# Start-up clearing of the stacked q and k operands: the shared helper split into three fills, the parity-0 fills spread over the Vector and GpSimd engines, and the semaphores that publish them

A Trainium2 kernel in raw Bass, reviewed for correctness before it was run.

## The reference

~~~python
import numpy as np
import jax
import jax.numpy as jnp
def _softmax(x, axis=-1):
    return jax.nn.softmax(x, axis=axis)
def _gelu(x):
    return jax.nn.gelu(x, approximate=True)
def _silu(x):
    return jax.nn.silu(x)
def _sigmoid(x):
    return jax.nn.sigmoid(x)
def _layernorm(x, axis=-1, eps=1e-05):
    m = jnp.mean(x, axis=axis, keepdims=True)
    v = jnp.var(x, axis=axis, keepdims=True)
    return (x - m) / jnp.sqrt(v + eps)
def _scatter_add(tgt, idx, src, axis=0):
    return tgt.at[idx].add(src)
def _segment_sum(src, seg, n):
    return jax.ops.segment_sum(src, seg, n)
kernel_name = 'mk_seq_preln_d1_jaxref_r8_f59ed2'
def setup_inputs(seed: int=0):
    np.random.seed(seed)
    _w = jnp.asarray
    def _L0_attn_setup():
        import jax, jax.numpy as jnp
        import numpy as np
        NUM_HEADS = 16
        def _stablemax3_s(x):
            pos = 1.0 + x * (1.0 + 0.5 * x * (1.0 + x / 3.0))
            neg = 1.0 / (1.0 - x * (1.0 - 0.5 * x * (1.0 - x / 3.0)))
            return jnp.where(x >= 0, pos, neg)
        def stablemax3(logits, axis=-1):
            logits = logits - jnp.max(logits, axis=axis, keepdims=True)
            s = _stablemax3_s(logits)
            return s / jnp.sum(s, axis=axis, keepdims=True)
        key = jax.random.key(seed)
        k1, k2, k3 = jax.random.split(key, 3)
        B, S, D = (2, 256, 128)
        x = jax.random.normal(k1, (B, S, D), dtype=jnp.float32)
        w_qkv = jax.random.normal(k2, (3 * D, D), dtype=jnp.float32) * 0.02
        w_out = jax.random.normal(k3, (D, D), dtype=jnp.float32) * 0.02
        b_out = jnp.zeros((D,), dtype=jnp.float32)
        return {'x': x, 'w_qkv': w_qkv, 'w_out': w_out, 'b_out': b_out}
    _L0_attn_in = _L0_attn_setup()
    def _L0_ffn_setup():
        import jax, jax.numpy as jnp
        import numpy as np
        B, S, D, F, E, K = (4, 256, 128, 512, 4, 2)
        key = jax.random.key(seed)
        k = jax.random.split(key, 6)
        x = jax.random.normal(k[0], (B, S, D), jnp.float32)
        router_w = jax.random.normal(k[1], (D, E), jnp.float32) * D ** (-0.5)
        router_b = jnp.zeros((E,), jnp.float32)
        w1 = jax.random.normal(k[2], (E, D, F), jnp.float32) * 0.02
        w3 = jax.random.normal(k[3], (E, D, F), jnp.float32) * 0.02
        w2 = jax.random.normal(k[4], (E, F, D), jnp.float32) * 0.02
        return {'x': x, 'router_w': router_w, 'router_b': router_b, 'w1': w1, 'w3': w3, 'w2': w2}
    _L0_ffn_in = _L0_ffn_setup()
    _d = {'L0_attn_x': _L0_attn_in['x'], 'L0_attn_w_qkv': _L0_attn_in['w_qkv'], 'L0_attn_w_out': _L0_attn_in['w_out'], 'L0_attn_b_out': _L0_attn_in['b_out'], 'L0_ffn_router_w': _L0_ffn_in['router_w'], 'L0_ffn_router_b': _L0_ffn_in['router_b'], 'L0_ffn_w1': _L0_ffn_in['w1'], 'L0_ffn_w3': _L0_ffn_in['w3'], 'L0_ffn_w2': _L0_ffn_in['w2']}
    _x0 = _d['L0_attn_x']
    _d['L0_attn_x'] = jax.random.normal(jax.random.fold_in(jax.random.key(seed), 1), (32, 256, 128), dtype=_x0.dtype)
    del _x0
    return _d
def reference(L0_attn_x, L0_attn_w_qkv, L0_attn_w_out, L0_attn_b_out, L0_ffn_router_w, L0_ffn_router_b, L0_ffn_w1, L0_ffn_w3, L0_ffn_w2):
    def _L0_attn_ref(x, w_qkv, w_out, b_out):
        import jax, jax.numpy as jnp
        import numpy as np
        NUM_HEADS = 16
        def _stablemax3_s(x):
            pos = 1.0 + x * (1.0 + 0.5 * x * (1.0 + x / 3.0))
            neg = 1.0 / (1.0 - x * (1.0 - 0.5 * x * (1.0 - x / 3.0)))
            return jnp.where(x >= 0, pos, neg)
        def stablemax3(logits, axis=-1):
            logits = logits - jnp.max(logits, axis=axis, keepdims=True)
            s = _stablemax3_s(logits)
            return s / jnp.sum(s, axis=axis, keepdims=True)
        B, S, D = x.shape
        H = NUM_HEADS
        hd = D // H
        scale = hd ** (-0.5)
        qkv = x @ w_qkv.T
        qkv = qkv.reshape(B, S, 3, H, hd)
        qkv = jnp.transpose(qkv, (2, 0, 3, 1, 4))
        q, k, v = (qkv[0], qkv[1], qkv[2])
        attn = jnp.einsum('bhsd,bhtd->bhst', q, k) * scale
        attn = stablemax3(attn, axis=-1)
        out = jnp.einsum('bhst,bhtd->bhsd', attn, v)
        out = jnp.transpose(out, (0, 2, 1, 3)).reshape(B, S, D)
        return out @ w_out.T + b_out
    def _L0_ffn_ref(x, router_w, router_b, w1, w3, w2):
        import jax, jax.numpy as jnp
        import numpy as np
        B, S, D, F, E, K = (4, 256, 128, 512, 4, 2)
        b, s, d = x.shape
        T = b * s
        e = router_w.shape[1]
        xf = x.reshape(T, d)
        logits = xf @ router_w + router_b
        probs = jax.nn.softmax(logits, axis=-1)
        top_p, top_i = jax.lax.top_k(probs, K)
        top_p = top_p / jnp.sum(top_p, axis=-1, keepdims=True)
        gates = jnp.zeros((T, e), xf.dtype).at[jnp.arange(T)[:, None], top_i].add(top_p)
        h = jax.nn.silu(jnp.einsum('td,edf->etf', xf, w1)) * jnp.einsum('td,edf->etf', xf, w3)
        expert_out = jnp.einsum('etf,efd->etd', h, w2)
        out = jnp.einsum('te,etd->td', gates, expert_out)
        return out.reshape(b, s, d)
    x = L0_attn_x
    x = x + _L0_attn_ref(_layernorm(x, axis=-1), L0_attn_w_qkv, L0_attn_w_out, L0_attn_b_out)
    x = x + _L0_ffn_ref(_layernorm(x, axis=-1), L0_ffn_router_w, L0_ffn_router_b, L0_ffn_w1, L0_ffn_w3, L0_ffn_w2)
    return x
_drawn_inputs = setup_inputs
def setup_inputs(seed=0):
    import zlib
    import numpy as np
    out = dict(_drawn_inputs(seed))
    spreads = {'L0_attn_b_out': (0.0, 0.1), 'L0_ffn_router_b': (0.0, 0.8)}
    factors = {'L0_attn_w_qkv': 8.0,
     'L0_attn_w_out': 8.0,
     'L0_ffn_router_w': 8.0,
     'L0_ffn_w1': 6.373,
     'L0_ffn_w3': 6.343,
     'L0_ffn_w2': 6.352}
    for name, (base, spread) in spreads.items():
        noise = np.random.default_rng([zlib.crc32(name.encode()), seed]).standard_normal(out[name].shape)
        drawn = base * np.exp(spread * noise) if base else spread * noise
        out[name] = jnp.asarray(drawn.astype(out[name].dtype))
    for name, factor in factors.items():
        out[name] = (out[name] * factor).astype(out[name].dtype)
    return out
~~~

## The kernel before

This version passed the check below.

Parts that the change does not touch are left out, as marked.

~~~python
import concourse.bass as bass
from concourse import mybir
from contextlib import ExitStack
def attention_then_experts_kernel(nc: bass.Bass, x: bass.AP, w_qkv: bass.AP, w_out: bass.AP, b_out: bass.AP,
                                  router_w: bass.AP, router_b: bass.AP, w1: bass.AP, w3: bass.AP, w2: bass.AP,
                                  out: bass.AP):
    F32 = mybir.dt.float32
    F32R = mybir.dt.float32r
    ALU = mybir.AluOpType
    ACT = mybir.ActivationFunctionType
    AX = mybir.AxisListType
    B, S, D = x.shape
    E, _, F = w1.shape
    H = 16
    HD = D // H
    SCALE = float(HD) ** -0.5
    EPS = 1e-5
    C = S // 128
    G = H // 4
    FB = F // 128
    NB = E * FB
    U = G * C
    MROW = 96
    KROWS = MROW + 2
    UP = NB // 2
    scratch = nc.dram_tensor("qk_scratch", [4, 128, S], F32).ap()
# ... lines 27 to 29 left out
    with ctx:
        def sb(name, shape, dt=F32):
            return ctx.enter_context(nc.sbuf_tensor(name, shape, dt))
        def sem(name):
            return ctx.enter_context(nc.semaphore(name))
# ... lines 35 to 42 left out
        rw_hi = sb("rw_hi", [128, E], F32R)
        rw_lo = sb("rw_lo", [128, E], F32R)
        b_out_all = sb("b_out_all", [128, D])
        router_b_all = sb("router_b_all", [128, E])
        earlier = sb("earlier", [128, E, E])
        x_in = sb("x_in", [128, C, D])
        xn = sb("xn", [128, C, D])
        xn_T = sb("xn_T", [128, S])
        qk = sb("qk", [128, 2 * S])
        qk_split = sb("qk_split", [128, 2, 2 * S], F32R)
        q_stack = [sb(f"q_stack{i}", [128, H, S], F32R) for i in range(2)]
        k_stack = [sb(f"k_stack{i}", [128, H, S], F32R) for i in range(2)]
        v_pad = [sb(f"v_pad{i}", [128, C, H, 32]) for i in range(2)]
        mx = sb("mx", [128, C, H])
        m_split = sb("m_split", [H // 2, 2, S], F32R)
        w_sq = sb("w_sq", [128, 2, 4 * S])
        poly = sb("poly", [128, U, 4 * S])
        o_T = sb("o_T", [128, G, S])
        den_r = sb("den_r", [128, C, H])
        attn = sb("attn", [128, C, D])
        attn_T = sb("attn_T", [128, S])
        x_res = sb("x_res", [128, C, D])
        x_resb = sb("x_resb", [128, C, D])
        y_acc = [sb(f"y_acc{i}", [128, C, D]) for i in range(2)]
        two = sb("two", [128, 1])
        zero = sb("zero", [128, 1])
        stats = sb("stats", [128, 2 * C, 6])
        mean_var = sb("mean_var", [128, 2 * C, 2])
        eps_all = sb("eps_all", [128, 2 * C])
        minus_half = sb("minus_half", [128, 2 * C])
        three_halves = sb("three_halves", [128, 2 * C])
        half_var = sb("half_var", [128, 2 * C])
        var_eps = sb("var_eps", [128, 2 * C])
        ln_var = sb("ln_var", [128, 2 * C])
        rstd0 = sb("rstd0", [128, 2 * C])
        newton = sb("newton", [128, 2 * C])
        rstd = sb("rstd", [128, 2 * C])
        xn2 = sb("xn2", [128, C, D])
        xn2_T = sb("xn2_T", [128, S])
        xn2_hi = sb("xn2_hi", [128, S], F32R)
        xn2_lo = sb("xn2_lo", [128, S], F32R)
        silu_a = sb("silu_a", [128, 2, 2 * S])
        hid = sb("hid", [128, NB, S])
        logits = sb("logits", [128, C, E])
        top_l = sb("top_l", [128, C])
        shifted = sb("shifted", [128, C, E])
        exp_l = sb("exp_l", [128, C, E])
        above = sb("above", [128, C, E, E])
        equal = sb("equal", [128, C, E, E])
        rank = sb("rank", [128, C, E])
        chosen = sb("chosen", [128, C, E])
        chosen_sum = sb("chosen_sum", [128, C])
        chosen_r = sb("chosen_r", [128, C])
        gates = [sb(f"gates{i}", [128, C, E]) for i in range(2)]
        sc = ctx.enter_context(nc.psum_tensor("sc", [128, 2, 4 * S], F32))
        up_a = ctx.enter_context(nc.psum_tensor("up_a", [128, 2 * S], F32))
        up_b = ctx.enter_context(nc.psum_tensor("up_b", [128, 2 * S], F32))
        pv = ctx.enter_context(nc.psum_tensor("pv", [128, 2, S], F32))
        misc = ctx.enter_context(nc.psum_tensor("misc", [128, 512], F32))
        ld_proj = sem("ld_proj")
        ld_bias = sem("ld_bias")
        ld_experts = sem("ld_experts")
        ident_ok = sem("ident_ok")
        consts_ok = sem("consts_ok")
        consts_v = sem("consts_v")
        blank = [sem(f"blank{i}") for i in range(2)]
        split_ok = sem("split_ok")
        wT_full = sem("wT_full")
        proj_ok = sem("proj_ok")
        x_loaded = sem("x_loaded")
        xr_loaded = sem("xr_loaded")
        xres_ok = sem("xres_ok")
        agg_ok = sem("agg_ok")
        var_ok = sem("var_ok")
        lnv_ok = sem("lnv_ok")
        rstd0_ok = sem("rstd0_ok")
        newton_step = sem("newton_step")
        rstd_ok = sem("rstd_ok")
        xn_ok = sem("xn_ok")
        xn2_ok = sem("xn2_ok")
        xnT_full = sem("xnT_full")
        xnT_ok = sem("xnT_ok")
        qk_full = sem("qk_full")
        qk_out = sem("qk_out")
        qk_hi_ok = sem("qk_hi_ok")
        qk_ok = sem("qk_ok")
        v_full = sem("v_full")
        v_ok = sem("v_ok")
        qk_stored = sem("qk_stored")
        stacked = [sem(f"stacked{i}") for i in range(2)]
        s_full = sem("s_full")
        s_used = sem("s_used")
        mT_full = sem("mT_full")
        m_hi_ok = sem("m_hi_ok")
        m_ok = sem("m_ok")
        m_stacked = [[sem(f"m_stacked{h}{i}") for i in range(2)] for h in range(2)]
        w_full = sem("w_full")
        sq_ok = sem("sq_ok")
        poly_ok = sem("poly_ok")
        ln_ok = sem("ln_ok")
        p_ok = sem("p_ok")
        pv_full = sem("pv_full")
        o_ok0 = sem("o_ok0")
        o_ok1 = sem("o_ok1")
        oq_full = sem("oq_full")
        den_ok = sem("den_ok")
        attn_ok = sem("attn_ok")
        attnT_full = sem("attnT_full")
        attnT_ok = sem("attnT_ok")
        res_full = sem("res_full")
        y_ok = sem("y_ok")
        xn2T_full = sem("xn2T_full")
        xn2_out = sem("xn2_out")
        xn2_hi_ok = sem("xn2_hi_ok")
        xn2_lo_ok = sem("xn2_lo_ok")
        lg_full = sem("lg_full")
        lg_ok = sem("lg_ok")
        shift_ok = sem("shift_ok")
        exp_ok = sem("exp_ok")
        top_ok = sem("top_ok")
        compared = sem("compared")
        rank_step = sem("rank_step")
        gates_ok = sem("gates_ok")
        a_full = sem("a_full")
        silu_ok = sem("silu_ok")
        b_full = sem("b_full")
        hid_ok = sem("hid_ok")
        down_full = sem("down_full")
        acc_ok = sem("acc_ok")
        stored = [sem(f"stored{i}") for i in range(2)]
        RANK = 2 + E.bit_length() - 1
        GATE = 4
        def no(i, off):
            return 2 * i + off
        def has(i, off):
            return not isinstance(i, int) or 0 <= no(i, off) < B
        def after(eng, s, count):
            if not isinstance(count, int) or count > 0:
                eng.wait_ge(s, count)
        def pair_count(i, off, each):
            return (i + off // 2 + 1) * each
        def over_batches(eng, half_a, half_b):
            for n in range(-2, 4):
                half_a(n // 2, n % 2)
                half_b(n // 2, n % 2)
            with eng.Fori(2, B // 2 - 1) as i:
                for off in range(2):
                    half_a(i, off)
                    half_b(i, off)
            for n in range(B - 2, B + 2):
                half_a(n // 2, n % 2)
                half_b(n // 2, n % 2)
        def blank_stacks(eng, par):
            eng.memset(q_stack[par][0:MROW].bitcast(F32), 0.0).then_inc(blank[par], 1)
            eng.memset(k_stack[par][0:MROW].bitcast(F32), 0.0).then_inc(blank[par], 1)
            eng.wait_ge(blank[par], 2)
            eng.memset(k_stack[par][MROW:KROWS].bitcast(F32), 1.0).then_inc(blank[par], 1)
            eng.wait_ge(blank[par], 3)
        block = ctx.enter_context(nc.Block())
        @block.sync
        def _(sp):
            sp.dma_start(poly[:, 4, 0:3 * D].rearrange("p (s d) -> p s d", s=3),
                         w_qkv.rearrange("(s o) d -> o s d", s=3)).then_inc(ld_proj, 16)
            sp.dma_start(poly[:, 4, 3 * D:4 * D], w_out).then_inc(ld_proj, 16)
            def other_weights():
                sp.dma_start(b_out_all[:], row_to_all(b_out, D)).then_inc(ld_bias, 16)
                sp.dma_start(router_b_all[:], row_to_all(router_b, E)).then_inc(ld_bias, 16)
                sp.dma_start(rw_raw[:], router_w).then_inc(ld_bias, 16)
                sp.dma_start(poly[:, 0:2, :].rearrange("p a (b f) -> p (a b) f", b=2),
                             w1.rearrange("e d f -> d e f")).then_inc(ld_experts, 16)
                sp.dma_start(poly[:, 2:4, :].rearrange("p a (b f) -> p (a b) f", b=2),
                             w3.rearrange("e d f -> d e f")).then_inc(ld_experts, 16)
                sp.dma_start(w2_sb[:], w2.rearrange("e (c p) d -> p (e c) d", p=128)).then_inc(ld_experts, 16)
            def value(v):
                if not isinstance(v, int):
                    sp.compute_val(v)
                return v
            def address(offset):
                value(offset)
                value(offset * 4)
                return offset
            def batch_at(t, offset):
                return bass.AP(t.tensor, offset, [[D, 128], [128 * D, C], [1, D]])
            def first_half(i, off):
                n = no(i, off)
                par = (off + 1) % 2
                xn_used, x_from, y_from = value(n + 2), address((n + 2) * S * D), address(n * S * D)
                split, scratch_read, w_used = value(n + 2), value(pair_count(i, off, 128)), value(U * n)
                stored_qk, res_used = value(16 * (n + 2)), value(n)
                if has(i, off + 2):
                    after(sp, xn_ok, xn_used)
                    sp.dma_start(x_in[:], batch_at(x, x_from)).then_inc(x_loaded, 16)
                if isinstance(i, int) and n == -2:
                    other_weights()
                if has(i, off + 1):
                    after(sp, qk_ok, split)
                    after(sp, stacked[1 - par], scratch_read)
                    sp.dma_start(scratch.rearrange("a p t -> p a t"),
                                 qk_split[:].rearrange("p a t -> p (a t)").rearrange(
                                     "p (a t) -> p a t", t=S).bitcast(F32)).then_inc(qk_stored, 16)
                    after(sp, w_full, w_used)
                    sp.wait_ge(qk_stored, stored_qk)
                    if isinstance(i, int) and 0 <= n + 1 < 2:
                        sp.wait_ge(blank[par], 3)
                    for stack, parts in ((q_stack, (0, 0, 2, 2)), (k_stack, (1, 3, 1, 3))):
                        for r, part in enumerate(parts):
                            sp.dma_start(stack[par][HD * r:HD * (r + 1), :, :].bitcast(F32),
                                         scratch[part].rearrange("(h d) t -> d h t", d=HD)).then_inc(stacked[par], 16)
                if has(i, off):
                    after(sp, xres_ok, res_used)
                    sp.dma_start(x_res[:], batch_at(x, y_from)).then_inc(xr_loaded, 16)
            def second_half(i, off):
                n = no(i, off)
                m_split_at, added, out_at = [value(2 * (n + 1) + h + 1) for h in range(2)], value(E * C * (n - 1)), address((n - 2) * S * D)
                if has(i, off + 1):
                    par = (off + 1) % 2
                    for h in range(2):
                        heads = slice(h * H // 2, (h + 1) * H // 2)
                        sp.wait_ge(m_ok, m_split_at[h])
                        for a in range(2):
                            sp.dma_start(q_stack[par][MROW + a:MROW + a + 1, heads, :].bitcast(F32),
                                         m_split[:, a, :].bitcast(F32)).then_inc(m_stacked[h][par], 16)
                if has(i, off - 2):
                    par = off % 2
                    sp.wait_ge(acc_ok, added)
                    sp.dma_start(batch_at(out, out_at), y_acc[par][:]).then_inc(stored[par], 16)
            over_batches(sp, first_half, second_half)
            for par in range(2):
                sp.wait_ge(stored[par], 16 * (B // 2))
        @block.gpsimd
        def _(pool):
            nc.gpsimd.memset(ident[:], 0.0).then_inc(consts_ok, 1)
            nc.gpsimd.memset(earlier[:], 1.0).then_inc(consts_ok, 1)
            nc.gpsimd.memset(eps_all[:], EPS)
            nc.gpsimd.memset(minus_half[:], -0.5)
            nc.gpsimd.memset(zero[:], 0.0)
            nc.gpsimd.memset(three_halves[:], 1.5).then_inc(consts_ok, 1)
            pool.wait_ge(consts_ok, 3)
            nc.gpsimd.affine_select(out=ident[:], in_=ident[:], compare_op=ALU.not_equal, fill=1.0, base=0,
                                    pattern=[[-1, 128]], channel_multiplier=1).then_inc(ident_ok, 1)
            nc.gpsimd.affine_select(out=earlier[:], in_=earlier[:], compare_op=ALU.is_ge, fill=0.0, base=-1,
                                    pattern=[[1, E], [-1, E]], channel_multiplier=0).then_inc(consts_ok, 1)
            pool.wait_ge(consts_ok, 4)
            def first_half(i, off):
                if has(i, off + 1):
                    m = no(i, off) + 1
                    pool.wait_ge(qk_out, m + 1)
                    after(pool, qk_stored, 16 * m)
                    nc.gpsimd.tensor_tensor(qk_split[:, 0, :], qk[:], zero[:].to_broadcast([128, 2 * S]), ALU.add).then_inc(qk_hi_ok, 1)
                    pool.wait_ge(qk_hi_ok, m + 1)
                    nc.gpsimd.tensor_tensor(qk_split[:, 1, :], qk[:], qk_split[:, 0, :].bitcast(F32),
                                            ALU.subtract).then_inc(qk_ok, 1)
                if isinstance(i, int) and no(i, off) == -1:
                    blank_stacks(pool, 1)
                if isinstance(i, int) and no(i, off) == 0:
                    pool.wait_ge(ld_bias, 16 * 3)
                if has(i, off):
                    m = no(i, off)
                    pool.wait_ge(xr_loaded, 16 * (m + 1))
                    after(pool, y_ok, C * m)
                    for c in range(C):
                        last = nc.gpsimd.tensor_tensor(x_resb[:, c, :], x_res[:, c, :], b_out_all[:], ALU.add)
                    last.then_inc(xres_ok, 1)
            def second_half(i, off):
                lo, hi = (0 if has(i, off - 1) else C), (2 * C if has(i, off + 2) else C)
                if lo < hi:
                    n = no(i, off)
                    k = n + 2
                    s = slice(lo, hi)
                    pool.wait_ge(agg_ok, k + 1)
                    nc.gpsimd.tensor_tensor(var_eps[:, s], mean_var[:, s, 1], eps_all[:, s], ALU.add).then_inc(var_ok, 1)
                    pool.wait_ge(var_ok, k + 1)
                    nc.gpsimd.tensor_tensor(half_var[:, s], var_eps[:, s], minus_half[:, s],
                                            ALU.mult).then_inc(newton_step, 1)
                    pool.wait_ge(rstd0_ok, k + 1)
                    nc.gpsimd.tensor_tensor(newton[:, s], rstd0[:, s], rstd0[:, s], ALU.mult).then_inc(newton_step, 1)
                    pool.wait_ge(newton_step, 4 * k + 2)
                    nc.gpsimd.tensor_tensor(newton[:, s], newton[:, s], half_var[:, s], ALU.mult).then_inc(newton_step, 1)
                    pool.wait_ge(newton_step, 4 * k + 3)
                    nc.gpsimd.tensor_tensor(newton[:, s], newton[:, s], three_halves[:, s],
                                            ALU.add).then_inc(newton_step, 1)
                    pool.wait_ge(newton_step, 4 * k + 4)
                    if has(i, off - 1):
                        after(pool, xn2T_full, n - 1)
                    if has(i, off + 2):
                        after(pool, xnT_full, n + 2)
                    nc.gpsimd.tensor_tensor(rstd[:, s], rstd0[:, s], newton[:, s], ALU.mult).then_inc(rstd_ok, 1)
                    nc.gpsimd.drain()
                    for t in range(lo, hi):
                        dst, src = ((xn2[:, t, :], y_acc[(off - 1) % 2][:, t, :]) if t < C
                                    else (xn[:, t - C, :], x_in[:, t - C, :]))
                        ins = nc.gpsimd.tensor_scalar(dst, src, mean_var[:, t, 0:1], rstd[:, t:t + 1], ALU.subtract,
                                                      ALU.mult)
                        if t == C - 1:
                            ins.then_inc(xn2_ok, 1)
                        if t == 2 * C - 1:
                            ins.then_inc(xn_ok, 1)
                if has(i, off - 1):
                    m = no(i, off) - 1
                    pool.wait_ge(xn2_out, m + 1)
                    after(pool, b_full, UP * m)
                    after(pool, lg_full, m)
                    nc.gpsimd.tensor_tensor(xn2_hi[:], xn2_T[:], zero[:].to_broadcast([128, S]), ALU.add).then_inc(xn2_hi_ok, 1)
                    pool.wait_ge(xn2_hi_ok, m + 1)
                    nc.gpsimd.tensor_tensor(xn2_lo[:], xn2_T[:], xn2_hi[:].bitcast(F32),
                                            ALU.subtract).then_inc(xn2_lo_ok, 1)
                    m = no(i, off) - 1
                    pool.wait_ge(compared, m + 1)
                    for c in range(C):
                        last = nc.gpsimd.tensor_tensor(equal[:, c], equal[:, c], earlier[:], ALU.mult)
                    last.then_inc(rank_step, 1)
                    pool.wait_ge(rank_step, RANK * m + 1)
                    nc.gpsimd.tensor_tensor(above[:].rearrange("p c i j -> p (c i j)"),
                                            above[:].rearrange("p c i j -> p (c i j)"),
                                            equal[:].rearrange("p c i j -> p (c i j)"),
                                            ALU.add).then_inc(rank_step, 1)
                    j, step = E // 2, 2
                    while j:
                        pool.wait_ge(rank_step, RANK * m + step)
                        dst = above[:, :, :, 0:j] if j > 1 else rank[:].unsqueeze(3)
                        nc.gpsimd.tensor_tensor(dst, above[:, :, :, 0:j], above[:, :, :, j:2 * j],
                                                ALU.add).then_inc(rank_step, 1)
                        j, step = j // 2, step + 1
            over_batches(pool, first_half, second_half)
        @block.scalar
        def _(act):
# ... lines 369 to 412 left out
                    act.wait_ge(poly_ok, U * n + C * (g + 1))
                    nc.scalar.activation(poly[:, C * g:C * (g + 1), :], poly[:, C * g:C * (g + 1), :], ACT.Ln,
                                         bias=two[:]).then_inc(ln_ok, 1)
                def weights_of(g):
                    act.wait_ge(ln_ok, G * n + g + 1)
                    nc.scalar.activation(poly[:, C * g:C * (g + 1), :], poly[:, C * g:C * (g + 1), :], ACT.Exp,
                                         scale=-1.0).then_inc(p_ok, 1)
                if has(i, off):
                    log_of(0)
                if has(i, off):
                    log_of(1)
                lo, hi = (0 if has(i, off - 1) else C), (2 * C if has(i, off + 2) else C)
                if lo < hi:
                    k = n + 2
                    s = slice(lo, hi)
                    act.wait_ge(var_ok, k + 1)
                    nc.scalar.activation(ln_var[:, s], var_eps[:, s], ACT.Ln).then_inc(lnv_ok, 1)
                    act.wait_ge(lnv_ok, k + 1)
                    after(act, rstd_ok, k)
                    nc.scalar.activation(rstd0[:, s], ln_var[:, s], ACT.Exp, scale=-0.5).then_inc(rstd0_ok, 1)
                for g in range(G):
                    if has(i, off):
                        if 0 < g < G - 1:
                            log_of(g + 1)
                        weights_of(g)
                    if g == 1 and has(i, off - 1):
                        m = n - 1
                        act.wait_ge(xn2T_full, m + 1)
                        after(act, xn2_lo_ok, m)
                        nc.scalar.copy(xn2_T[:], misc[:, 0:S]).then_inc(xn2_out, 1)
                if has(i, off - 1):
                    m = n - 1
                    act.wait_ge(shift_ok, m + 1)
                    after(act, gates_ok, GATE * m)
                    nc.scalar.activation(exp_l[:], shifted[:], ACT.Exp).then_inc(exp_ok, 1)
            act.wait_ge(consts_v, 4)
            over_batches(act, first_half, second_half)
        @block.vector
        def _(dve):
            nc.vector.memset(two[:], 2.0).then_inc(consts_v, 1)
            for par in range(2):
                nc.vector.memset(v_pad[par][:], 0.0)
            nc.vector.memset(gates[0][:], 0.0).then_inc(consts_v, 1)
            dve.wait_ge(consts_v, 2)
            for par in range(2):
                nc.vector.memset(v_pad[par][:, :, :, HD], 1.0).then_inc(consts_v, 1)
            dve.wait_ge(wT_full, 1)
            by_part = misc[:].rearrange("p (s d) -> p s d", s=4)
            for part, factor in ((0, 1.0), (1, -SCALE), (2, 1.0), (3, 1.0)):
                nc.vector.tensor_scalar(proj_T[:, part, :], by_part[:, part, :], factor, None,
                                        ALU.mult).then_inc(proj_ok, 1)
            def split_weights(k, hi, lo, raw):
                nc.vector.tensor_copy(hi, raw).then_inc(split_ok, 1)
                dve.wait_ge(split_ok, 2 * k + 1)
                nc.vector.tensor_tensor(lo, raw, hi.bitcast(F32), ALU.subtract).then_inc(split_ok, 1)
            def split_w1():
                dve.wait_ge(ld_experts, 16 * 3)
                split_weights(0, w1_hi[:].rearrange("p e f -> p (e f)"), w1_lo[:].rearrange("p e f -> p (e f)"),
                              poly[:, 0:2, :].rearrange("p a n -> p (a n)"))
            def split_w3_and_router():
                split_weights(1, w3_hi[:].rearrange("p e f -> p (e f)"), w3_lo[:].rearrange("p e f -> p (e f)"),
                              poly[:, 2:4, :].rearrange("p a n -> p (a n)"))
                dve.wait_ge(ld_bias, 16 * 3)
                split_weights(2, rw_hi[:], rw_lo[:], rw_raw[:])
            def first_half(i, off):
                n = no(i, off)
                def hidden(u):
                    k = UP * (n - 2) + u
                    dve.wait_ge(b_full, k + 1)
                    dve.wait_ge(silu_ok, k + 1)
                    if u == 0:
                        after(dve, down_full, E * (n - 2))
                    nc.vector.tensor_tensor(hid[:, 2 * u:2 * u + 2, :].rearrange("p a t -> p (a t)"),
                                            silu_a[:, u % 2, :], up_b[:], ALU.mult).then_inc(hid_ok, 1)
                def polynomial(u):
                    k = U * n + u
                    dve.wait_ge(sq_ok, k + 1)
                    if u % C == 0:
                        after(dve, pv_full, G * (n - 1) + u // C + 1)
                    nc.vector.scalar_tensor_tensor(poly[:, u, :], w_sq[:, u % 2, :], 3.0, sc[:, u % 2, :],
                                                   ALU.add, ALU.mult).then_inc(poly_ok, 1)
                def gate_step(k):
                    m, par = n - 2, off % 2
                    if k == 0:
                        dve.wait_ge(rank_step, RANK * (m + 1))
                        dve.wait_ge(exp_ok, m + 1)
                        op = nc.vector.scalar_tensor_tensor(chosen[:], rank[:], 1.5, exp_l[:], ALU.is_lt, ALU.mult)
                    if k == 1:
                        dve.wait_ge(gates_ok, GATE * m + 1)
                        op = nc.vector.tensor_reduce(chosen_sum[:], chosen[:], AX.X, ALU.add)
                    if k == 2:
                        dve.wait_ge(gates_ok, GATE * m + 2)
                        op = nc.vector.reciprocal(chosen_r[:], chosen_sum[:])
                    if k == 3:
                        dve.wait_ge(gates_ok, GATE * m + 3)
                        op = nc.vector.tensor_tensor(gates[par][:], chosen[:],
                                                     chosen_r[:].unsqueeze(2).to_broadcast([128, C, E]), ALU.mult)
                    op.then_inc(gates_ok, 1)
                if has(i, off - 1):
                    dve.wait_ge(pv_full, G * n)
                    after(dve, oq_full, C * (n - 1))
                    nc.vector.tensor_copy(o_T[:, 2:4, :], pv[:]).then_inc(o_ok1, 1)
                if has(i, off + 1):
                    m = n + 1
                    dve.wait_ge(xnT_full, m + 1)
                    after(dve, v_full, m)
                    nc.vector.tensor_copy(xn_T[:], misc[:, 0:S]).then_inc(xnT_ok, 1)
                if isinstance(i, int) and n == -1:
                    blank_stacks(dve, 0)
                if isinstance(i, int) and n == 0:
                    split_w3_and_router()
                for u in range(U):
                    if has(i, off - 2):
                        hidden(u)
                    if has(i, off):
                        polynomial(u)
                    if u in (1, 2, 3, 4) and has(i, off - 2):
                        gate_step(u - 1)
                    if u in (2, 3) and has(i, off - 1):
                        m, c = n - 1, u - 2
                        by_head = (misc[:] if c == 0 else pv[:].rearrange("p a t -> p (a t)")).rearrange(
                            "p (h e) -> p h e", e=32)
                        dve.wait_ge(oq_full, C * m + c + 1)
                        nc.vector.reciprocal(den_r[:, c, :], by_head[:, :, HD]).then_inc(den_ok, 1)
                        dve.wait_ge(den_ok, C * m + c + 1)
                        after(dve, attnT_full, m)
                        nc.vector.tensor_tensor(attn[:, c, :].rearrange("p (h d) -> p h d", d=HD),
                                                by_head[:, :, 0:HD],
                                                den_r[:, c, :].unsqueeze(2).to_broadcast([128, H, HD]),
                                                ALU.mult).then_inc(attn_ok, 1)
                    if u == 4 and has(i, off + 2):
                        dve.wait_ge(x_loaded, 16 * (n + 3))
                        for c in range(C):
                            nc.vector.bn_stats(stats[:, C + c, :], x_in[:, c, :])
                    if u == 6 and has(i, off - 1):
                        m, par = n - 1, (off - 1) % 2
                        dve.wait_ge(res_full, m + 1)
                        dve.wait_ge(xres_ok, m + 1)
                        after(dve, stored[par], pair_count(i, off - 3, 16))
                        for c in range(C):
                            nc.vector.tensor_tensor(y_acc[par][:, c, :], misc[:, c * D:(c + 1) * D],
                                                    x_resb[:, c, :], ALU.add).then_inc(y_ok, 1)
                if isinstance(i, int) and n == -1:
                    split_w1()
            def second_half(i, off):
                n = no(i, off)
                def statistics():
                    lo, hi = (0 if has(i, off - 1) else C), (2 * C if has(i, off + 2) else C)
                    k = n + 2
                    if lo < hi:
                        if has(i, off - 1):
                            dve.wait_ge(y_ok, C * n)
                        after(dve, xn_ok, min(n + 2, B) if isinstance(i, int) else n + 2)
                        after(dve, xn2_ok, n - 1)
                        for c in range(C if has(i, off - 1) else 0):
                            nc.vector.bn_stats(stats[:, c, :], y_acc[(off - 1) % 2][:, c, :])
                        nc.vector.drain()
                        for s in range(lo, hi):
                            last = nc.vector.bn_aggr(mean_var[:, s, :], stats[:, s, :])
                        last.then_inc(agg_ok, 1)
                def scores_max(u):
                    g, c = u // C, u % C
                    dve.wait_ge(s_full, U * (n + 1) + u + 1)
                    if u == 0:
                        after(dve, mT_full, 2 * (n + 1))
                    nc.vector.tensor_reduce(mx[:, c, 4 * g:4 * g + 4],
                                            sc[:, u % 2, :].rearrange("p (j t) -> p j t", j=4), AX.X, ALU.min,
                                            negate=True).then_inc(s_used, 1)
                def add_expert(e):
                    m, par = n - 2, off % 2
                    dve.wait_ge(down_full, E * m + e + 1)
                    bank = (up_a, up_b)[e % 2]
                    for c in range(C):
                        after(dve, acc_ok, E * C * m + C * e - (C - 1) + c if e else 0)
                        nc.vector.scalar_tensor_tensor(y_acc[par][:, c, :], bank[:, c * D:(c + 1) * D],
# ... lines 588 to 642 left out
        def _(pe):
# ... lines 644 to 689 left out
            def distances(i, off, u):
# ... lines 691 to 698 left out
                for j in range(4):
                    last = nc.tensor.matmul(sc[:, u % 2, j * S:(j + 1) * S],
                                            k_stack[par][0:KROWS, 4 * g + j, c * 128:(c + 1) * 128],
                                            q_stack[par][0:KROWS, 4 * g + j, :], start=True, stop=True)
                last.then_inc(w_full, 1)
            def first_half(i, off):
# ... lines 705 to 769 left out
            def second_half(i, off):
                n = no(i, off)
                if isinstance(i, int) and n == 0:
                    pe.wait_ge(split_ok, 6)
                    pe.wait_ge(ld_experts, 16 * 3)
                def scores(u):
# ... lines 776 to 783 left out
                    for j in range(4):
                        last = nc.tensor.matmul(sc[:, u % 2, j * S:(j + 1) * S],
                                                q_stack[par][0:MROW, 4 * g + j, c * 128:(c + 1) * 128],
                                                k_stack[par][0:MROW, 4 * g + j, :], start=True, stop=True)
                    last.then_inc(s_full, 1)
                def down(e):
# ... lines 790 to 862 left out
_INS = ['L0_attn_x', 'L0_attn_w_qkv', 'L0_attn_w_out', 'L0_attn_b_out', 'L0_ffn_router_w', 'L0_ffn_router_b',
        'L0_ffn_w1', 'L0_ffn_w3', 'L0_ffn_w2']
_OUTS = [((32, 256, 128), 'float32')]
def kernel(**inputs):
# ... lines 867 to 872 left out
    for name in _INS:
        a = _np.ascontiguousarray(inputs[name])
        arrays[f"in_{name}_dram"] = a
        args.append(nc.dram_tensor(f"in_{name}_dram", a.shape, _mybir.dt.from_np(a.dtype), kind="ExternalInput").ap())
    for i, (shape, dtype) in enumerate(_OUTS):
        dt = _mybir.dt.from_np(_np.dtype(dtype))
        args.append(nc.dram_tensor(f"out_{i}_dram", shape, dt, kind="ExternalOutput").ap())
# ... lines 880 to 884 left out
~~~

## The change

The change shortens the Vector engine's start-up for batch 0. The fill of `q_stack[0]` moves ahead of the wait for the first transposed activations, so it runs while the engine would otherwise idle. The rows of ones in `k_stack[0]` move to GpSimd, which writes them right after its constants, and the Vector engine no longer waits on its own fills. A new pair of semaphores, `ones_ok`, reports the ones rows, and the loading queue waits for both kinds of fill before it fills the stacks.

~~~diff
--- before.py
+++ after.py
@@ -105,8 +105,9 @@
         ident_ok = sem("ident_ok")
         consts_ok = sem("consts_ok")
         consts_v = sem("consts_v")
         blank = [sem(f"blank{i}") for i in range(2)]
+        ones_ok = [sem(f"ones_ok{i}") for i in range(2)]
         split_ok = sem("split_ok")
         wT_full = sem("wT_full")
         proj_ok = sem("proj_ok")
         x_loaded = sem("x_loaded")
@@ -191,14 +192,14 @@
                     half_b(i, off)
             for n in range(B - 2, B + 2):
                 half_a(n // 2, n % 2)
                 half_b(n // 2, n % 2)
-        def blank_stacks(eng, par):
+        def blank_q(eng, par):
             eng.memset(q_stack[par][0:MROW].bitcast(F32), 0.0).then_inc(blank[par], 1)
+        def blank_k(eng, par):
             eng.memset(k_stack[par][0:MROW].bitcast(F32), 0.0).then_inc(blank[par], 1)
-            eng.wait_ge(blank[par], 2)
-            eng.memset(k_stack[par][MROW:KROWS].bitcast(F32), 1.0).then_inc(blank[par], 1)
-            eng.wait_ge(blank[par], 3)
+        def blank_k_ones(eng, par):
+            eng.memset(k_stack[par][MROW:KROWS].bitcast(F32), 1.0).then_inc(ones_ok[par], 1)
         block = ctx.enter_context(nc.Block())
         @block.sync
         def _(sp):
             sp.dma_start(poly[:, 4, 0:3 * D].rearrange("p (s d) -> p s d", s=3),
@@ -242,9 +243,10 @@
                                      "p (a t) -> p a t", t=S).bitcast(F32)).then_inc(qk_stored, 16)
                     after(sp, w_full, w_used)
                     sp.wait_ge(qk_stored, stored_qk)
                     if isinstance(i, int) and 0 <= n + 1 < 2:
-                        sp.wait_ge(blank[par], 3)
+                        sp.wait_ge(blank[par], 2)
+                        sp.wait_ge(ones_ok[par], 1)
                     for stack, parts in ((q_stack, (0, 0, 2, 2)), (k_stack, (1, 3, 1, 3))):
                         for r, part in enumerate(parts):
                             sp.dma_start(stack[par][HD * r:HD * (r + 1), :, :].bitcast(F32),
                                          scratch[part].rearrange("(h d) t -> d h t", d=HD)).then_inc(stacked[par], 16)
@@ -282,8 +284,10 @@
                                     pattern=[[-1, 128]], channel_multiplier=1).then_inc(ident_ok, 1)
             nc.gpsimd.affine_select(out=earlier[:], in_=earlier[:], compare_op=ALU.is_ge, fill=0.0, base=-1,
                                     pattern=[[1, E], [-1, E]], channel_multiplier=0).then_inc(consts_ok, 1)
             pool.wait_ge(consts_ok, 4)
+            blank_k_ones(pool, 0)
+            pool.wait_ge(ones_ok[0], 1)
             def first_half(i, off):
                 if has(i, off + 1):
                     m = no(i, off) + 1
                     pool.wait_ge(qk_out, m + 1)
@@ -292,9 +296,13 @@
                     pool.wait_ge(qk_hi_ok, m + 1)
                     nc.gpsimd.tensor_tensor(qk_split[:, 1, :], qk[:], qk_split[:, 0, :].bitcast(F32),
                                             ALU.subtract).then_inc(qk_ok, 1)
                 if isinstance(i, int) and no(i, off) == -1:
-                    blank_stacks(pool, 1)
+                    blank_q(pool, 1)
+                    blank_k(pool, 1)
+                    pool.wait_ge(blank[1], 2)
+                    blank_k_ones(pool, 1)
+                    pool.wait_ge(ones_ok[1], 1)
                 if isinstance(i, int) and no(i, off) == 0:
                     pool.wait_ge(ld_bias, 16 * 3)
                 if has(i, off):
                     m = no(i, off)
@@ -475,8 +483,10 @@
                 dve.wait_ge(ld_bias, 16 * 3)
                 split_weights(2, rw_hi[:], rw_lo[:], rw_raw[:])
             def first_half(i, off):
                 n = no(i, off)
+                if isinstance(i, int) and n == -1:
+                    blank_q(dve, 0)
                 def hidden(u):
                     k = UP * (n - 2) + u
                     dve.wait_ge(b_full, k + 1)
                     dve.wait_ge(silu_ok, k + 1)
@@ -517,9 +527,9 @@
                     dve.wait_ge(xnT_full, m + 1)
                     after(dve, v_full, m)
                     nc.vector.tensor_copy(xn_T[:], misc[:, 0:S]).then_inc(xnT_ok, 1)
                 if isinstance(i, int) and n == -1:
-                    blank_stacks(dve, 0)
+                    blank_k(dve, 0)
                 if isinstance(i, int) and n == 0:
                     split_w3_and_router()
                 for u in range(U):
                     if has(i, off - 2):
~~~

## The check

The check is the build for the chip, then a run in the instruction-level simulator with its race detector on. The run must end, and the outputs must be finite and agree with the reference within bounds. The ways it can end:

A. it passes
B. a data race: two accesses to the same memory (SBUF, PSUM or DRAM) that nothing orders, a PSUM bank conflict among them
C. a semaphore race: a wait that different increments can meet, or an increment or clear that is not ordered with a wait and can change what the wait sees
D. deadlock or hang: instructions wait on each other for ever, whether the build finds the cycle, the simulator stops, or the run times out
E. NaN or inf turns up in an output or on the way
F. wrong values: finite, but they differ from the reference by more than the check allows
G. a read of memory that was never written or still holds another tile's data, or an access out of bounds
H. the build refuses the kernel: no space, an operand or instruction that the hardware rules do not allow, or a check of the builder such as low-precision accumulation
I. the chip stops the program with an error

## The review, before the run

**Counts on `blank` and `ones_ok`.** `blank[0]` now gets two increments, from `blank_q(dve, 0)` and `blank_k(dve, 0)`, both on the Vector engine and in program order. `blank[1]` gets two, both from GpSimd. Each `ones_ok[par]` gets one, from GpSimd.

The visible waits are `sp.wait_ge(blank[par], 2)`, `sp.wait_ge(ones_ok[par], 1)`, `pool.wait_ge(blank[1], 2)` and the two GpSimd waits on `ones_ok`. Each asks for the full total, so no partial set of increments can satisfy one. No visible line still waits for 3.

**Trips.** In the SP `first_half`, n = -1 has off = 1 and par = 0, and n = 0 has off = 0 and par = 1. The guard `0 <= n + 1 < 2` selects exactly these two trips. The Vector fills run at n = -1 for parity 0. The GpSimd fills for parity 1 also run at n = -1, before SP needs them at n = 0. The `isinstance(i, int)` test keeps all of this out of the `Fori` body.

**Deadlock.** `blank_q(dve, 0)` stands before `dve.wait_ge(xnT_full, m + 1)` and has no wait of its own, so it can only delay the copy. `blank_k_ones(pool, 0)` follows `consts_ok` reaching 4, which GpSimd itself supplies. At n = -1 nothing on the path to `xnT_full` or `qk_out` needs the stacks.

**Parity-0 `k_stack`, now written by two engines.** GpSimd writes partitions 96 to 97 and the Vector engine writes 0 to 95, with no order between them. The partition ranges are disjoint and also fall in separate 32-partition groups. The version that passed already has four unordered DMAs writing different eight-row partition ranges of the same columns, so the detector distinguishes partitions. Lost order here is harmless.

**Readers.** PE reads `k_stack[par][0:KROWS]` and `q_stack[par][0:KROWS]`. SP issues the stack loads only after both waits, and their completion on `stacked` carries the fills to PE. This is the same chain as before, with one more semaphore. Loads cover rows 0 to 31, zeros remain in 32 to 95, ones sit in `k_stack` rows 96 and 97, and `m_split` fills those rows of `q_stack`. No row is left unwritten.

**Order lost on the Vector engine.** The old helper's waits for 2 and 3 also held back later Vector instructions, and the Trainium skill's VectorE page says program order alone does not make a same-engine read-after-write safe. So what follows at n = -1 needs checking.
- `bn_stats` into `stats[:, C + c, :]` follows the n = -2 `bn_aggr` that read it. It waits for `x_loaded` at 32. That load waits for `xn_ok` at 1, which follows `agg_ok` at 1, so the order survives.
- `split_w1` writes `w1_hi` and `w1_lo` for the first time, after `ld_experts`, and has its own `split_ok` wait between the two parts.
- The second `bn_aggr` into `mean_var` comes after a wait on `xn_ok` and a drain.
- The next `xn_T` copy waits for `v_full`.

None of these depended on the removed waits.

**Early `q_stack[0]` fill.** No visible instruction touches that tensor before this point. Weight staging uses `poly`, and the stacks are separate allocations.

**Build rules.** The memsets keep their shapes, their F32 bitcasts and their start partitions of 0 and 96. GpSimd already wrote the 96-row form for parity 1. Two more semaphores bring the count to about 79, below the 256 on the core, of which some are reserved. No SBUF or PSUM is added.

**Numerics.** The same constants reach the same rows, so the results should be unchanged.

**Least trusted place.** The omitted PE lines around `distances` and `scores` deserve the least trust. A wait there for `blank[par]` at 3 would now never be met. PE already gets the fills through `stacked`, so such a wait would have been redundant, and the omitted lines are marked as untouched.

Chances: A 93%, B 2.5%, C 1%, D 2%, E 0.3%, F 0.5%, G 0.3%, H 0.3%, I 0.1%.

Forecast: A.

## The result

The version passed the check.

## An earlier try

An earlier version of this change failed with a semaphore race:

~~~text
SemaphoreRace: DVE (I-1657) increments semaphore 106:blank0 from 1 to 2 and is not ordered after Pool (I-356)'s wait for it >= 1, which can be met by Pool (I-354) (incremented it to 1) and also by this update: on hardware the wait may pass after either.
~~~

From that version to this one:

~~~diff
--- before.py
+++ after.py
@@ -100,18 +100,19 @@
         pv = ctx.enter_context(nc.psum_tensor("pv", [128, 2, S], F32))
         misc = ctx.enter_context(nc.psum_tensor("misc", [128, 512], F32))
         ld_proj = sem("ld_proj")
         ld_bias = sem("ld_bias")
         ld_experts = sem("ld_experts")
         ident_ok = sem("ident_ok")
         consts_ok = sem("consts_ok")
         consts_v = sem("consts_v")
         blank = [sem(f"blank{i}") for i in range(2)]
+        ones_ok = [sem(f"ones_ok{i}") for i in range(2)]
         split_ok = sem("split_ok")
         wT_full = sem("wT_full")
         proj_ok = sem("proj_ok")
         x_loaded = sem("x_loaded")
         xr_loaded = sem("xr_loaded")
         xres_ok = sem("xres_ok")
         agg_ok = sem("agg_ok")
         var_ok = sem("var_ok")
         lnv_ok = sem("lnv_ok")
@@ -191,19 +192,19 @@
                     half_b(i, off)
             for n in range(B - 2, B + 2):
                 half_a(n // 2, n % 2)
                 half_b(n // 2, n % 2)
         def blank_q(eng, par):
             eng.memset(q_stack[par][0:MROW].bitcast(F32), 0.0).then_inc(blank[par], 1)
         def blank_k(eng, par):
             eng.memset(k_stack[par][0:MROW].bitcast(F32), 0.0).then_inc(blank[par], 1)
         def blank_k_ones(eng, par):
-            eng.memset(k_stack[par][MROW:KROWS].bitcast(F32), 1.0).then_inc(blank[par], 1)
+            eng.memset(k_stack[par][MROW:KROWS].bitcast(F32), 1.0).then_inc(ones_ok[par], 1)
         block = ctx.enter_context(nc.Block())
         @block.sync
         def _(sp):
             sp.dma_start(poly[:, 4, 0:3 * D].rearrange("p (s d) -> p s d", s=3),
                          w_qkv.rearrange("(s o) d -> o s d", s=3)).then_inc(ld_proj, 16)
             sp.dma_start(poly[:, 4, 3 * D:4 * D], w_out).then_inc(ld_proj, 16)
             def other_weights():
                 sp.dma_start(b_out_all[:], row_to_all(b_out, D)).then_inc(ld_bias, 16)
                 sp.dma_start(router_b_all[:], row_to_all(router_b, E)).then_inc(ld_bias, 16)
@@ -237,19 +238,20 @@
                 if has(i, off + 1):
                     after(sp, qk_ok, split)
                     after(sp, stacked[1 - par], scratch_read)
                     sp.dma_start(scratch.rearrange("a p t -> p a t"),
                                  qk_split[:].rearrange("p a t -> p (a t)").rearrange(
                                      "p (a t) -> p a t", t=S).bitcast(F32)).then_inc(qk_stored, 16)
                     after(sp, w_full, w_used)
                     sp.wait_ge(qk_stored, stored_qk)
                     if isinstance(i, int) and 0 <= n + 1 < 2:
-                        sp.wait_ge(blank[par], 3)
+                        sp.wait_ge(blank[par], 2)
+                        sp.wait_ge(ones_ok[par], 1)
                     for stack, parts in ((q_stack, (0, 0, 2, 2)), (k_stack, (1, 3, 1, 3))):
                         for r, part in enumerate(parts):
                             sp.dma_start(stack[par][HD * r:HD * (r + 1), :, :].bitcast(F32),
                                          scratch[part].rearrange("(h d) t -> d h t", d=HD)).then_inc(stacked[par], 16)
                 if has(i, off):
                     after(sp, xres_ok, res_used)
                     sp.dma_start(x_res[:], batch_at(x, y_from)).then_inc(xr_loaded, 16)
             def second_half(i, off):
                 n = no(i, off)
@@ -278,34 +280,34 @@
             nc.gpsimd.memset(zero[:], 0.0)
             nc.gpsimd.memset(three_halves[:], 1.5).then_inc(consts_ok, 1)
             pool.wait_ge(consts_ok, 3)
             nc.gpsimd.affine_select(out=ident[:], in_=ident[:], compare_op=ALU.not_equal, fill=1.0, base=0,
                                     pattern=[[-1, 128]], channel_multiplier=1).then_inc(ident_ok, 1)
             nc.gpsimd.affine_select(out=earlier[:], in_=earlier[:], compare_op=ALU.is_ge, fill=0.0, base=-1,
                                     pattern=[[1, E], [-1, E]], channel_multiplier=0).then_inc(consts_ok, 1)
             pool.wait_ge(consts_ok, 4)
             blank_k_ones(pool, 0)
-            pool.wait_ge(blank[0], 1)
+            pool.wait_ge(ones_ok[0], 1)
             def first_half(i, off):
                 if has(i, off + 1):
                     m = no(i, off) + 1
                     pool.wait_ge(qk_out, m + 1)
                     after(pool, qk_stored, 16 * m)
                     nc.gpsimd.tensor_tensor(qk_split[:, 0, :], qk[:], zero[:].to_broadcast([128, 2 * S]), ALU.add).then_inc(qk_hi_ok, 1)
                     pool.wait_ge(qk_hi_ok, m + 1)
                     nc.gpsimd.tensor_tensor(qk_split[:, 1, :], qk[:], qk_split[:, 0, :].bitcast(F32),
                                             ALU.subtract).then_inc(qk_ok, 1)
                 if isinstance(i, int) and no(i, off) == -1:
                     blank_q(pool, 1)
                     blank_k(pool, 1)
                     pool.wait_ge(blank[1], 2)
                     blank_k_ones(pool, 1)
-                    pool.wait_ge(blank[1], 3)
+                    pool.wait_ge(ones_ok[1], 1)
                 if isinstance(i, int) and no(i, off) == 0:
                     pool.wait_ge(ld_bias, 16 * 3)
                 if has(i, off):
                     m = no(i, off)
                     pool.wait_ge(xr_loaded, 16 * (m + 1))
                     after(pool, y_ok, C * m)
                     for c in range(C):
                         last = nc.gpsimd.tensor_tensor(x_resb[:, c, :], x_res[:, c, :], b_out_all[:], ALU.add)
                     last.then_inc(xres_ok, 1)
~~~

## Which parts matter

Each of these was run through the same check:

- the change without its part at lines 246 to 246 (from `sp.wait_ge(blank[par], 3)`) of the kernel before: deadlocked ("DeadlockException: Deadlock detected! / simulate(): machine quiescent with 47 timeline(s) still parked — deadlock: /   core 0 I-1669: parked on SemWait { wait: SyncWait { sync_type: semaphore, id: 135, ant_name: Some("s_full"), wait_mode: sem_ge_imm, wait_value: Some(1), wait_reg: None }, receive_overhead_ns: 7 }")

## Why

**One semaphore per writing engine for parity 0.** `blank_q(dve, 0)` and `blank_k(dve, 0)` each raise `blank[0]` once, both from the Vector engine. `blank_k_ones(pool, 0)` raises `ones_ok[0]` once, from GpSimd. For parity 1, GpSimd raises `blank[1]` twice and `ones_ok[1]` once. Every visible wait on these four semaphores asks for the full total, 2 or 1, so no other increment can stand in for the one that is meant.

The earlier try shows the slip. There the ones fill raised `blank[0]`, and GpSimd followed it with `pool.wait_ge(blank[0], 1)`. The total was 3, one increment from GpSimd and two from the Vector engine. In the reported run GpSimd's increment came first and the Vector engine took the count from 1 to 2.

Nothing orders the Vector engine's first fill, `blank_q(dve, 0)`, with that wait, so it could have raised the count to 1 and let GpSimd pass before its own memset finished. The tool reported that as a semaphore race. SP's wait for 3 was for the full total and is not what the message names.

**The count that SP waits for.** In SP's `first_half`, trip n = -1 has par = 0. The wait there comes before the loads into the stacks. With `blank[0]` reaching only 2, it must be `sp.wait_ge(blank[par], 2)`; the kernel adds `sp.wait_ge(ones_ok[par], 1)` for the third fill.

The run without this part kept the wait for 3 and deadlocked. In code order, SP's `first_half` at n = -1 stops at `sp.wait_ge(blank[par], 3)`. The Vector engine's two fills at n = -1 complete, and no third increment exists anywhere.

The stack loads that follow SP's wait are then never issued, so `stacked[0]` stays at 0. The printed line shows an instruction parked on `s_full` at 1. That matches `dve.wait_ge(s_full, U * (n + 1) + u + 1)` for n = -1, u = 0, which is 1. The PE lines that would join `stacked` to `s_full` are left out, so this middle link is inferred.

**Fills against loads.** The loads write rows 0 to 31 of each stack, inside the rows 0 to 95 that were cleared. A late clear would erase loaded data. For parity 0 the Vector engine's clear of `k_stack[0]` follows the `xn_T` copy and raises no other visible semaphore that SP waits on, so the `blank` wait is what orders it.

The `ones_ok` wait looks covered already. GpSimd waits for `ones_ok[0]` before the split that raises `qk_ok`, and SP waits for `qk_ok`. A version without the `ones_ok` wait alone was not run.

**Two engines in one tensor.** The Vector engine clears rows 0 to 95 of `k_stack[0]` while GpSimd writes rows 96 and 97. The old helper ordered those two fills by its own wait, which is gone. An order probably remains: GpSimd waits for `ones_ok[0]` before it writes `xn`, and the Vector engine's clear follows its wait for `xnT_full`; the PE lines between are left out, so this is inferred. The partitions are disjoint, so no order is needed. The race detector accepted it.

**Waits removed from the Vector stream.** Later Vector work at n = -1 carries its own waits. For example, the statistics of batch 1 wait for `x_loaded` at 32. SP issues that load after `xn_ok` reaches 1, which follows the first `agg_ok`.

The runs do not show how much time is saved, nor what happens when each half of the SP change is left out by itself.

## On a chip

The simulator pass does not show whether the earlier `q_stack[0]` fill saves time on a chip; no timing is shown. By the code, the moved fills reach SP through semaphore increments attached to the memsets and not through program order, which agrees with the rule on the Trainium skill's PSUM page that the increment belongs on the producing engine instruction. No chip run is shown.

## The review in hindsight

The forecast of A was right. The deciding step was the first count: "Each asks for the full total, so no partial set of increments can satisfy one." That is exactly the property the earlier try lacked, where a wait for 1 stood on a semaphore with three increments from two engines. The note "No visible line still waits for 3" covers the other failure, the deadlock of the run that kept the old SP wait.

The treatment of the two engines in `k_stack[0]` argued from disjoint partitions, with the four unordered stack loads as a precedent. Its "with no order between them" overlooked the probable path from GpSimd's wait on `ones_ok[0]` through `xn` to `xnT_full`; the conclusion does not depend on it. The check of the Vector instructions that lost the helper's waits was worked with numbers (`x_loaded` at 32, `xn_ok` at 1). The weight put on the omitted PE lines was reasonable, and nothing came of it.

The review could also have noted that `qk_ok` already orders the ones rows before SP's loads, which would have closed that path a second time.

## What to carry to other kernels

When a group of fills is split over two engines, list every increment of the shared semaphore by engine and compare it with every wait. A wait below the total that another engine's increment can also meet is a semaphore race, even where the final reader waits for the full total. When increments move to a new semaphore, recount the old one at every waiter: lower each count that included the moved increments, and check that a reader which needs the moved work is still ordered after it. A wait for more than the remaining total never ends. The deadlock message may print a waiter far downstream of that line.
